# Causal mask of the self-attention row-maximum pass: mask tables, their load and copies, and the matmuls that apply them

A Trainium2 kernel in raw Bass, reviewed for correctness before it was run.

## The reference

~~~python
import numpy as np
import jax
import jax.numpy as jnp
def _softmax(x, axis=-1):
    return jax.nn.softmax(x, axis=axis)
def _gelu(x):
    return jax.nn.gelu(x, approximate=True)
def _silu(x):
    return jax.nn.silu(x)
def _sigmoid(x):
    return jax.nn.sigmoid(x)
def _layernorm(x, axis=-1, eps=1e-05):
    m = jnp.mean(x, axis=axis, keepdims=True)
    v = jnp.var(x, axis=axis, keepdims=True)
    return (x - m) / jnp.sqrt(v + eps)
def _scatter_add(tgt, idx, src, axis=0):
    return tgt.at[idx].add(src)
def _segment_sum(src, seg, n):
    return jax.ops.segment_sum(src, seg, n)
kernel_name = 'mk_decoder_postln_d1_seqx_r4_041e54'
def setup_inputs(seed: int=0):
    np.random.seed(seed)
    _w = jnp.asarray
    def _rec_inputs():
        import jax
        import jax.numpy as jnp
        _rk = jax.random.key(seed)
        x = 7.22e-05 + 1 * jax.random.normal(jax.random.fold_in(_rk, 1), (64, 128, 256), jnp.float32)
        _lenS = 128 - jax.random.randint(jax.random.fold_in(_rk, 7), (64,), 0, max(1, 128 // 4) + 1, jnp.int32)
        _lenS2 = 128 - jax.random.randint(jax.random.fold_in(_rk, 8), (64,), 0, max(1, 128 // 4) + 1, jnp.int32)
        _ctx_1024P = jax.random.normal(jax.random.fold_in(_rk, 11), (64, 16, 256), jnp.float32)
        _ctx_1024c = jax.random.dirichlet(jax.random.fold_in(_rk, 511), 0.3 * jnp.ones((16,), jnp.float32), (64, 128))
        _ctx_1024t = jnp.einsum('bsk,bkd->bsd', _ctx_1024c, _ctx_1024P)
        _ctx_1024t = _ctx_1024t * jax.lax.rsqrt(jnp.mean(jnp.square(_ctx_1024t)) + 1e-12) * 0.953939
        ctx_1024 = 4.13588e-05 + 0.999923 * (_ctx_1024t + 0.3 * jax.random.normal(jax.random.fold_in(_rk, 611), (64, 128, 256), jnp.float32))
        return (x, ctx_1024)
    x, ctx_1024 = _rec_inputs()
    def _L0_attn_setup():
        import jax, jax.numpy as jnp
        import numpy as np
        NUM_HEADS = 16
        N_EMBD = 256
        def alibi_bias(num_heads: int, seq_len: int) -> jnp.ndarray:
            pos = jnp.arange(seq_len, dtype=jnp.float32)
            dgrid = pos[None, :] - pos[:, None]
            slopes = 2.0 ** (-8.0 / num_heads * (jnp.arange(num_heads, dtype=jnp.float32) + 1.0))
            bias = slopes[:, None, None] * dgrid[None, :, :]
            return jnp.where(dgrid[None, :, :] > 0, -jnp.inf, bias)
        key = jax.random.key(seed)
        k1, k2, k3 = jax.random.split(key, 3)
        B, L, E = (2, 512, N_EMBD)
        x = jax.random.normal(k1, (B, L, E), dtype=jnp.float32)
        w_in = jax.random.normal(k2, (3 * E, E), dtype=jnp.float32) * 0.02
        w_out = jax.random.normal(k3, (E, E), dtype=jnp.float32) * 0.02
        return {'x': x, 'w_in': w_in, 'w_out': w_out}
    _L0_attn_all = _L0_attn_setup()
    _L0_attn_in = {k: v for k, v in _L0_attn_all.items() if k in ('w_in', 'w_out')}
    del _L0_attn_all
    def _L0_xattn_setup():
        import jax, jax.numpy as jnp
        import numpy as np
        B, S, D, H = (4, 512, 256, 16)
        DK = D // H
        def _split_heads(x):
            b, s, _ = x.shape
            return x.reshape(b, s, H, DK).transpose(0, 2, 1, 3)
        key = jax.random.key(seed)
        ks = jax.random.split(key, 8)
        scale = 1.0 / np.sqrt(D)
        return {'q': jax.random.normal(ks[0], (B, S, D), jnp.float32), 'k': jax.random.normal(ks[1], (B, S, D), jnp.float32), 'v': jax.random.normal(ks[2], (B, S, D), jnp.float32), 'Wq': jax.random.normal(ks[3], (D, D), jnp.float32) * scale, 'bq': jnp.zeros((D,), jnp.float32), 'Wk': jax.random.normal(ks[4], (D, D), jnp.float32) * scale, 'bk': jnp.zeros((D,), jnp.float32), 'Wv': jax.random.normal(ks[5], (D, D), jnp.float32) * scale, 'bv': jnp.zeros((D,), jnp.float32), 'Wo': jax.random.normal(ks[6], (D, D), jnp.float32) * scale, 'bo': jnp.zeros((D,), jnp.float32)}
    _L0_xattn_all = _L0_xattn_setup()
    _L0_xattn_in = {k: v for k, v in _L0_xattn_all.items() if k in ('Wq', 'bq', 'Wk', 'bk', 'Wv', 'bv', 'Wo', 'bo')}
    del _L0_xattn_all
    def _L0_ffn_setup():
        import jax, jax.numpy as jnp
        import numpy as np
        import math
        E = 8
        K = 2
        CF = 1.2
        D = 256
        H = 1024
        key = jax.random.key(seed)
        k0, k1, k2, k3 = jax.random.split(key, 4)
        B, T = (8, 512)
        x_btd = jax.random.normal(k0, (B, T, D), jnp.float32)
        Wr = jax.random.normal(k1, (D, E), jnp.float32) / np.sqrt(D)
        br = jnp.zeros((E,), jnp.float32)
        W1 = jax.random.normal(k2, (E, D, H), jnp.float32) / np.sqrt(D)
        b1 = jnp.zeros((E, H), jnp.float32)
        W2 = jax.random.normal(k3, (E, H, D), jnp.float32) / np.sqrt(H)
        b2 = jnp.zeros((E, D), jnp.float32)
        return dict(x_btd=x_btd, Wr=Wr, br=br, W1=W1, b1=b1, W2=W2, b2=b2)
    _L0_ffn_all = _L0_ffn_setup()
    _L0_ffn_in = {k: v for k, v in _L0_ffn_all.items() if k in ('Wr', 'br', 'W1', 'b1', 'W2', 'b2')}
    del _L0_ffn_all
    return {'x': x, 'ctx_1024': ctx_1024, 'L0_attn_w_in': _L0_attn_in['w_in'], 'L0_attn_w_out': _L0_attn_in['w_out'], 'L0_xattn_Wq': _L0_xattn_in['Wq'], 'L0_xattn_bq': _L0_xattn_in['bq'], 'L0_xattn_Wk': _L0_xattn_in['Wk'], 'L0_xattn_bk': _L0_xattn_in['bk'], 'L0_xattn_Wv': _L0_xattn_in['Wv'], 'L0_xattn_bv': _L0_xattn_in['bv'], 'L0_xattn_Wo': _L0_xattn_in['Wo'], 'L0_xattn_bo': _L0_xattn_in['bo'], 'L0_ffn_Wr': _L0_ffn_in['Wr'], 'L0_ffn_br': _L0_ffn_in['br'], 'L0_ffn_W1': _L0_ffn_in['W1'], 'L0_ffn_b1': _L0_ffn_in['b1'], 'L0_ffn_W2': _L0_ffn_in['W2'], 'L0_ffn_b2': _L0_ffn_in['b2']}
def reference(x, ctx_1024, L0_attn_w_in, L0_attn_w_out, L0_xattn_Wq, L0_xattn_bq, L0_xattn_Wk, L0_xattn_bk, L0_xattn_Wv, L0_xattn_bv, L0_xattn_Wo, L0_xattn_bo, L0_ffn_Wr, L0_ffn_br, L0_ffn_W1, L0_ffn_b1, L0_ffn_W2, L0_ffn_b2):
    import jax
    import jax.numpy as jnp
    def _L0_attn_ref(x, w_in, w_out):
        import jax, jax.numpy as jnp
        import numpy as np
        NUM_HEADS = 16
        N_EMBD = 256
        def alibi_bias(num_heads: int, seq_len: int) -> jnp.ndarray:
            pos = jnp.arange(seq_len, dtype=jnp.float32)
            dgrid = pos[None, :] - pos[:, None]
            slopes = 2.0 ** (-8.0 / num_heads * (jnp.arange(num_heads, dtype=jnp.float32) + 1.0))
            bias = slopes[:, None, None] * dgrid[None, :, :]
            return jnp.where(dgrid[None, :, :] > 0, -jnp.inf, bias)
        B, L, E = x.shape
        H = NUM_HEADS
        D = E // H
        qkv = jnp.einsum('ble,fe->blf', x, w_in)
        q, k, v = jnp.split(qkv, 3, axis=-1)
        def to_heads(t):
            return t.reshape(B, L, H, D).transpose(0, 2, 1, 3)
        q, k, v = (to_heads(q), to_heads(k), to_heads(v))
        scale = 1.0 / jnp.sqrt(jnp.asarray(D, dtype=x.dtype))
        scores = jnp.einsum('bhqd,bhkd->bhqk', q, k) * scale
        scores = scores + alibi_bias(H, L)[None]
        attn = jax.nn.softmax(scores, axis=-1)
        ctx = jnp.einsum('bhqk,bhkd->bhqd', attn, v)
        ctx = ctx.transpose(0, 2, 1, 3).reshape(B, L, E)
        return jnp.einsum('ble,fe->blf', ctx, w_out)
    def _L0_xattn_ref(q, k, v, Wq, bq, Wk, bk, Wv, bv, Wo, bo):
        import jax, jax.numpy as jnp
        import numpy as np
        B, S, D, H = (4, 512, 256, 16)
        DK = D // H
        def _split_heads(x):
            b, s, _ = x.shape
            return x.reshape(b, s, H, DK).transpose(0, 2, 1, 3)
        Q = _split_heads(q @ Wq + bq)
        K = _split_heads(k @ Wk + bk)
        V = _split_heads(v @ Wv + bv)
        scores = jnp.einsum('bhqd,bhkd->bhqk', Q, K)
        weights = jax.nn.softmax(scores, axis=-1)
        x = jnp.einsum('bhqk,bhkd->bhqd', weights, V)
        x = x.transpose(0, 2, 1, 3).reshape(q.shape[0], -1, D)
        return x @ Wo + bo
    def _L0_ffn_ref(x_btd, Wr, br, W1, b1, W2, b2):
        import jax, jax.numpy as jnp
        import numpy as np
        import math
        E = 8
        K = 2
        CF = 1.2
        D = 256
        H = 1024
        B, T, Dm = x_btd.shape
        N = B * T
        x = x_btd.reshape(N, Dm)
        cap = int(math.ceil(CF * N / E))
        probs = jax.nn.softmax(x @ Wr + br, axis=-1)
        gates, ids = jax.lax.top_k(probs, K)
        flat_ids = ids.reshape(-1)
        flat_g = gates.reshape(-1)
        M = N * K
        order = jnp.lexsort((-flat_g, flat_ids))
        s_ids = flat_ids[order]
        s_tok = (order // K).astype(jnp.int32)
        s_g = flat_g[order]
        counts = jnp.bincount(flat_ids, length=E)
        starts = jnp.concatenate([jnp.zeros((1,), counts.dtype), jnp.cumsum(counts)[:-1]])
        rank = jnp.arange(M) - starts[s_ids]
        valid = rank < cap
        pos = jnp.where(valid, s_ids * cap + rank, E * cap)
        disp_tok = jnp.zeros((E * cap + 1,), jnp.int32).at[pos].set(s_tok)[:E * cap]
        disp_g = jnp.zeros((E * cap + 1,), x.dtype).at[pos].set(s_g)[:E * cap]
        xg = x[disp_tok].reshape(E, cap, Dm)
        h = jax.nn.silu(jnp.einsum('ecd,edh->ech', xg, W1) + b1[:, None, :])
        out = jnp.einsum('ech,ehd->ecd', h, W2) + b2[:, None, :]
        gated = out * disp_g.reshape(E, cap, 1)
        y = jnp.zeros((N, Dm), x.dtype).at[disp_tok].add(gated.reshape(E * cap, Dm))
        return y.reshape(B, T, Dm)
    x = _layernorm(x + _L0_attn_ref(x, L0_attn_w_in, L0_attn_w_out), axis=-1)
    x = _layernorm(x + _L0_xattn_ref(x, ctx_1024, ctx_1024, L0_xattn_Wq, L0_xattn_bq, L0_xattn_Wk, L0_xattn_bk, L0_xattn_Wv, L0_xattn_bv, L0_xattn_Wo, L0_xattn_bo), axis=-1)
    x = _layernorm(x + _L0_ffn_ref(x, L0_ffn_Wr, L0_ffn_br, L0_ffn_W1, L0_ffn_b1, L0_ffn_W2, L0_ffn_b2), axis=-1)
    return x
_drawn_inputs = setup_inputs
def setup_inputs(seed=0):
    import zlib
    import numpy as np
    out = dict(_drawn_inputs(seed))
    spreads = {'L0_xattn_bq': (0.0, 0.1),
     'L0_xattn_bk': (0.0, 0.8),
     'L0_xattn_bv': (0.0, 0.1),
     'L0_xattn_bo': (0.0, 0.1),
     'L0_ffn_br': (0.0, 0.1),
     'L0_ffn_b1': (0.0, 0.317),
     'L0_ffn_b2': (0.0, 0.1)}
    factors = {}
    for name, (base, spread) in spreads.items():
        noise = np.random.default_rng([zlib.crc32(name.encode()), seed]).standard_normal(out[name].shape)
        drawn = base * np.exp(spread * noise) if base else spread * noise
        out[name] = jnp.asarray(drawn.astype(out[name].dtype))
    for name, factor in factors.items():
        out[name] = (out[name] * factor).astype(out[name].dtype)
    return out
~~~

## The kernel before

This version passed the check below.

Parts that the change does not touch are left out, as marked.

~~~python
import concourse.bass as bass
from concourse import mybir
from contextlib import ExitStack
FP32 = mybir.dt.float32
BF16 = mybir.dt.bfloat16
FP32R = mybir.dt.float32r
ALU = mybir.AluOpType
ACT = mybir.ActivationFunctionType
AX = mybir.AxisListType.X
P = 128
D = 256
H = 16
DK = D // H
NB = 4
G = NB * P
HALVES = D // P
HEADS_HALF = H // HALVES
VW = 32
EPS = 1e-5
def wait(eng, sem, value):
    if not isinstance(value, int) or value > 0:
        eng.wait_ge(sem, value)
def matmul3(nc, out, left, right, start, stop, pick_l, pick_r):
    for n, (a, b) in enumerate(((0, 0), (0, 1), (1, 0))):
        last = nc.tensor.matmul(out, pick_l(left, a), pick_r(right, b), start=(start and n == 0), stop=(stop and n == 2))
    return last
def attention_layers(nc, layer_groups, x_in, x_turned, ctx_turned, x1, x2_outs, w_self, w_cross, consts):
# ... lines 28 to 30 left out
    XB = 4
    tag = "at_"
    with ExitStack() as c:
        def sb(name, shape, dt=FP32):
            return c.enter_context(nc.sbuf_tensor(tag + name, shape, dt))
        def sem(name):
            return c.enter_context(nc.semaphore(tag + name))
# ... lines 38 to 54 left out
        sel = [sb(f"sel{i}", [P, HALVES, 2, P], BF16) for i in range(2)]
        mT = sb("mT", [P, 2, 2, P], BF16)
        ident = sb("ident", [P, P])
        ident_b = sb("ident_b", [P, P], BF16)
        mx = sb("mx", [P, 2, 16])
        fourth = sb("fourth", [P, 2, 4, P])
        m2 = sb("m2", [P, 2, 2, P], BF16)
        rden = sb("rden", [P, 2, 16])
        stats = sb("stats", [P, 2, 2, 6])
        mv = sb("mv", [P, 2, 2, 2])
        rstd = sb("rstd", [P, 2, 2])
        shift = sb("shift", [P, 2, 2])
        minus_half = sb("minus_half", [P, 2])
        q_scale = [sb(f"q_scale{i}", [P, 2]) for i in range(2)]
        q_shift = sb("q_shift", [P, HALVES, 2])
        past = sb("past", [P, 2, P], BF16)
        blocks = sb("blocks", [P, HALVES, 2, P], BF16)
        inside = sb("inside", [P, P], BF16)
        bq = sb("bq", [P, HALVES])
        bk = sb("bk", [P, HALVES])
        bv = sb("bv", [P, D])
        bo = sb("bo", [P, D])
        A = c.enter_context(nc.psum_tensor(tag + "A", [P, 4, 2, 2, P], FP32))
        B = [c.enter_context(nc.psum_tensor(f"{tag}B{i}", [P, G], FP32)) for i in range(2)]
        C = [c.enter_context(nc.psum_tensor(f"{tag}C{i}", [P, G], FP32)) for i in range(2)]
        w_in, small_in, table_in, w_ready, tables_ready, v_ready = (
            sem(n) for n in ("w_in", "small_in", "table_in", "w_ready", "tables_ready", "v_ready"))
        ident_in = sem("ident_in")
        wc_in, wc_hi, wc_ready, bias_in = sem("wc_in"), sem("wc_hi"), sem("wc_ready"), sem("bias_in")
        x_loaded = [sem(f"x_loaded{i}") for i in range(XB)]
        t_loaded = [sem(f"t_loaded{i}") for i in range(2)]
        y_stored = [sem(f"y_stored{i}") for i in range(4)]
        s_hi, s_lo = sem("s_hi"), sem("s_lo")
# ... lines 88 to 101 left out
        w_stage = y[:].rearrange("p u n d -> p (u n d)").rearrange("p (w t d) -> p w t d", w=4, t=HALVES)
        stage = pr[:].rearrange("p b i n a q -> p (b i n a q)")
        def cross(g):
            return g >= layer_groups
        def layer(g):
            return 1 if cross(g) else 0
        def tx(g, half):
            return 2 * (g - layer_groups) + half
        def stored_before(u):
            return sum(16 * (len(x2_outs) if cross(w // 2) else 1) for w in range(u % 4, u, 4))
        @block.sync
        def _(sp):
            def load_turned(g):
# ... lines 115 to 117 left out
                first = g % layer_groups * G
                src = (ctx_turned if cross(g) else x_turned)[:, first:first + G]
                sp.dma_start(turned[:, g % 2], src.rearrange("(t p) n -> p t n", p=P)).then_inc(t_loaded[g % 2], 16)
            def load_x(g):
# ... lines 122 to 126 left out
                first = g % layer_groups * G
                sp.dma_start(x[:, g % XB], (x1 if cross(g) else x_in)[first:first + G, :].rearrange("(b p) n -> p b n", p=P)).then_inc(x_loaded[g % XB], 16)
            def store(u):
                sp.wait_ge(y_ready, u + 1)
                first = u % (2 * layer_groups) * 2 * P
                for x_out in (x2_outs if cross(u // 2) else [x1]):
                    sp.dma_start(x_out[first:first + 2 * P, :].rearrange("(b p) n -> p b n", p=P),
                                 y[:, u % 4]).then_inc(y_stored[u % 4], 16)
            load_turned(0)
            for i, name in enumerate(("wq", "wk", "wv", "wo")):
                sp.dma_start(w_stage[:, i], w_self[name].rearrange("(t p) n -> p t n", p=P)).then_inc(w_in, 16)
            sp.dma_start(q_scale[0][:], consts["q_scale_self"]).then_inc(small_in, 16)
            sp.dma_start(ident[:], consts["ident"]).then_inc(ident_in, 16)
            sp.dma_start(stage[:, 2048:2560], consts["sel32_causal"]).then_inc(table_in, 16)
            sp.dma_start(stage[:, 2560:2688], consts["rows32_causal"]).then_inc(table_in, 16)
            sp.dma_start(stage[:, 2688:3200], consts["sel32"]).then_inc(table_in, 16)
            sp.dma_start(stage[:, 0:896], consts["past_tabs"]).then_inc(table_in, 16)
            load_x(0)
            load_turned(1)
            for g in range(1, XB - 1):
                load_x(g)
            for i, name in enumerate(("wq", "wk", "wv", "wo")):
                sp.dma_start(w_cross_in[:, i], w_cross[name].rearrange("(t p) n -> p t n", p=P)).then_inc(wc_in, 16)
            sp.dma_start(q_scale[1][:], consts["q_scale_cross"]).then_inc(bias_in, 16)
            sp.dma_start(bq[:], w_cross["bq"].rearrange("(t p) -> p t", p=P), allow_slow_non_contiguous=True).then_inc(bias_in, 16)
            sp.dma_start(bk[:], w_cross["bk"].rearrange("(t p) -> p t", p=P), allow_slow_non_contiguous=True).then_inc(bias_in, 16)
            sp.dma_start(bv[:], w_cross["bv"].rearrange("(a n) -> a n", a=1).to_broadcast([P, D])).then_inc(bias_in, 16)
            sp.dma_start(bo[:], w_cross["bo"].rearrange("(a n) -> a n", a=1).to_broadcast([P, D])).then_inc(bias_in, 16)
            for g in range(groups):
                if g + 2 < groups:
                    load_turned(g + 2)
                if g >= 1:
# ... lines 159 to 167 left out
        TABLES = 64
        BIASES = 80
        @block.tensor
        def _(pe):
            def source(g):
                return sT[:, g % 2]
            def turn_x(g, half):
# ... lines 175 to 178 left out
                for n in range(NB):
                    last = nc.tensor.matmul(b[:, n * P:(n + 1) * P], x[:, g % XB, n, half * P:(half + 1) * P], ident[:],
                                            start=True, stop=True, is_transpose=True)
                last.then_inc(tx_full, 1)
            def project_q(g, half):
                if half == 0:
                    if cross(g):
                        pe.wait_ge(tx_hi, tx(g, 1) + 1)
                        pe.wait_ge(tx_lo, tx(g, 1) + 1)
                    else:
                        pe.wait_ge(s_hi, g + 1)
                        pe.wait_ge(s_lo, g + 1)
                        if g >= 1:
                            pe.wait_ge(v_done, 2 * g)
                    if g == layer_groups:
                        pe.wait_ge(wc_ready, 1)
                else:
                    pe.wait_ge(q_done, 2 * g + 1)
                b = B[1]
                src = xT if cross(g) else source(g)
                for t in range(HALVES):
                    last = matmul3(nc, b[:, :], wq[layer(g)], src, t == 0, t == HALVES - 1,
# ... lines 201 to 203 left out
            def project_k(g, half):
                if half == 0:
# ... lines 206 to 209 left out
                    elif g == 1:
                        pe.wait_ge(v_done, 1)
                else:
                    pe.wait_ge(q_done, 2 * g + 2)
                b = B[half]
# ... lines 215 to 219 left out
            def project_v(g, i):
                if i == 0:
                    pe.wait_ge(k_done, 2 * g + 1)
                    if g >= 2:
                        pe.wait_ge(res_done, 2 * (g - 2) + 2)
                else:
                    pe.wait_ge(k_done, 2 * g + 2)
                b = B[i]
                for j in range(2):
                    n = 2 * i + j
                    for t in range(HALVES):
                        last = matmul3(nc, b[:, j * D:(j + 1) * D], source(g), wv[layer(g)], t == 0, t == HALVES - 1,
                                       lambda x_, a, t=t: x_[:, a, t, n * P:(n + 1) * P],
                                       lambda w_, a, t=t: w_[:, a, t, :])
                last.then_inc(v_full, 1)
            def maxima(k):
                g, np_, half = k // 4, k // 2 % 2, k % 2
                pe.wait_ge(q_done, 2 * g + half + 1)
                pe.wait_ge(k_done, 2 * g + half + 1)
                if k >= 2:
                    pe.wait_ge(exp_done, k - 1)
                qh = qp[:, g % 2, half].bitcast(BF16)
                kh = kt[:, g % 2, half].bitcast(BF16)
                causal = not cross(g)
                if causal:
                    for part in range(2):
                        for i in range(4):
                            rows = slice(32 * i, 32 * i + 32)
                            keys = (blocks[rows, half].unsqueeze(1).to_broadcast([32, 2, 2, P]) if part == 0 else
                                    inside[rows].unsqueeze(1).to_broadcast([32, 4, P]))
                            nc.tensor.matmul(A[:, i] if part == 0 else A[:, i].rearrange("p n a k -> p (n a) k"),
                                             past[rows, part, :], keys, start=(part == 0), stop=False, skip_group_check=True)
                for n in range(2):
                    tok = slice((2 * np_ + n) * 2 * P + 1, (2 * np_ + n + 1) * 2 * P, 2)
                    for a in range(2):
                        for i in range(4):
                            rows = slice(32 * i, 32 * i + 32)
                            last = nc.tensor.matmul(A[:, i, n, a, :], qh[rows, a, tok], kh[rows, tok],
                                                    start=(not causal and n == 0 and a == 0), stop=(n == 1 and a == 1),
                                                    skip_group_check=True)
                last.then_inc(max_full, 1)
            def turn_max(k):
                pe.wait_ge(m2_ready, k + 1)
                if k % 2 == 0 and k >= 2:
                    pe.wait_ge(o_copied, k - 1)
                elif k >= 3:
                    pe.wait_ge(t_done, k - 2)
                b = C[k % 2][:, :].bitcast(BF16)
                for n in range(2):
                    last = nc.tensor.matmul(b[:, n * P:(n + 1) * P], m2[:, k % 2, n, :], ident_b[:],
                                            start=True, stop=True, is_transpose=True)
                last.then_inc(mt_full, 1)
            def scores(k):
# ... lines 273 to 278 left out
                for n in range(2):
                    for a in range(2):
                        for i in range(4):
                            rows = slice(32 * i, 32 * i + 32)
                            nc.tensor.matmul(A[:, i, n, a, :], sel[layer(g)][rows, half, a, :], mT[rows, k % 2, n, :],
                                             start=(n == 0 and a == 0), stop=False, skip_group_check=True)
                for n in range(2):
                    tok = slice((2 * np_ + n) * P, (2 * np_ + n + 1) * P)
                    for i in range(4):
                        rows = slice(32 * i, 32 * i + 32)
                        last = nc.tensor.matmul(A[:, i, n, :, :], kt[rows, g % 2, half, tok], qp[rows, g % 2, half, :, tok],
                                                start=False, stop=(n == 1), skip_group_check=True)
                last.then_inc(score_full, 1)
            def weigh(k):
                g, np_, half = k // 4, k // 2 % 2, k % 2
                pe.wait_ge(exp_done if cross(g) else sel_done, k + 1)
                pe.wait_ge(v_done, 2 * g + np_ + 1)
                pe.wait_ge(mt_done, min(k + 2 - (k + 1) % 2, sets))
                wait(pe, o_copied, k)
                b = C[0]
                for n in range(2):
                    for quad in range(2):
                        for j in range(4):
                            last = nc.tensor.matmul(b[32 * j:32 * j + VW, (2 * n + quad) * P:(2 * n + quad + 1) * P],
                                                    v[:, g % 2, 2 * np_ + n, half * HEADS_HALF + 4 * quad + j, :],
                                                    pr[:, k % 2, 2 * quad + j // 2, n, j % 2, :], start=True, stop=True)
                last.then_inc(o_full, 1)
            def set_back(k):
# ... lines 307 to 313 left out
                for m in range(4):
                    last = nc.tensor.matmul(b[:, m * P:(m + 1) * P], oq[:, k % 2, m * P:(m + 1) * P], ident[:],
                                            start=True, stop=True, is_transpose=True)
                last.then_inc(t_full, 1)
            def output_back(u):
                pe.wait_ge(t_done, 2 * u + 2)
                b = C[1]
                for half in range(HALVES):
                    for n in range(2):
                        m = 2 * half + n
                        last = nc.tensor.matmul(b[:, m * P:(m + 1) * P], on[:, u % 2, n, half * P:(half + 1) * P], ident[:],
                                                start=True, stop=True, is_transpose=True)
                last.then_inc(ot_full, 1)
            def output(u):
                pe.wait_ge(ot_lo, u + 1)
                g = u // 2
                if u % 2 == 0:
# ... lines 331 to 333 left out
                    if g >= 1:
                        pe.wait_ge(res_done, u)
                else:
                    pe.wait_ge(res_done, u)
                    if g + 2 < groups:
# ... lines 339 to 515 left out
        def _(dve):
# ... lines 517 to 520 left out
            def take_v(g, i):
# ... lines 522 to 524 left out
                nc.vector.tensor_tensor(v[:, g % 2, 2 * i:2 * i + 2, :, 0:DK],
                                        B[i][:, :].rearrange("p (n h d) -> p n h d", n=2, h=H),
                                        bv[:, :].rearrange("p (h d) -> p h d", h=H).unsqueeze(1).to_broadcast([P, 2, H, DK]),
                                        ALU.add).then_inc(v_done, 1)
            def reduce_max(k):
# ... lines 530 to 536 left out
                if k >= 2:
                    dve.wait_ge(mt_full, k - 1)
                rows = m2[:, k % 2].rearrange("p n (i r) -> p n i r", i=4)
                top = mx[:, k % 2, :].rearrange("p (i n a) -> p n i a", i=4, n=2)
                nc.vector.tensor_copy(rows[:, :, :, 0:2], top).then_inc(split_hi, 1)
                dve.wait_ge(split_hi, k + 1)
                nc.vector.tensor_tensor(rows[:, :, :, 2:4], top, rows[:, :, :, 0:2], ALU.subtract).then_inc(m2_ready, 1)
            def take_max(k):
                dve.wait_ge(mt_full, k + 1)
# ... lines 546 to 549 left out
            def normalise_set(k):
# ... lines 551 to 560 left out
                out = on[:, u % 2, :, half * P:(half + 1) * P].rearrange("p n (h d) -> p n h d", d=DK)
                nc.vector.tensor_tensor(out, b[:, :, :, 0:DK], den.unsqueeze(3).to_broadcast([P, 2, HEADS_HALF, DK]),
                                        ALU.mult).then_inc(t_done, 1)
            def rest_o(u):
# ... lines 565 to 568 left out
            def residual(u):
                g, np_ = divmod(u, 2)
                dve.wait_ge(out_full, u + 1)
                if cross(g):
                    dve.wait_ge(xr_ready, g - layer_groups + 1)
                else:
                    dve.wait_ge(x_loaded[g % XB], 16 * (g // XB + 1))
                if u >= 4:
# ... lines 577 to 591 left out
                    ins = nc.vector.bn_aggr(mv[:, u % 2, n, :], stats[:, u % 2, n, :])
                ins.then_inc(stats_done, 1)
            nc.vector.memset(v[:, :, :, :, DK + 1:VW], 0.0)
            nc.vector.memset(v[:, :, :, :, DK:DK + 1], 1.0).then_inc(v_ready, 1)
            dve.wait_ge(w_in, 64)
            for i, wt in enumerate((wq, wk, wv, wo)):
                ins = nc.vector.tensor_copy(wt[0][:, 0], w_stage[:, i])
            ins.then_inc(hi_done, 1)
            dve.wait_ge(hi_done, 1)
            for i, wt in enumerate((wq, wk, wv, wo)):
                ins = nc.vector.tensor_tensor(wt[0][:, 1], w_stage[:, i], wt[0][:, 0].bitcast(FP32), ALU.subtract)
            ins.then_inc(w_ready, 1)
            dve.wait_ge(ident_in, 16)
            nc.vector.tensor_copy(ident_b[:], ident[:])
            dve.wait_ge(table_in, TABLES)
            nc.vector.tensor_copy(past[:].rearrange("p c q -> p (c q)"), stage[:, 0:256])
            nc.vector.tensor_copy(blocks[:].rearrange("p t a k -> p (t a k)"), stage[:, 256:768])
            nc.vector.tensor_copy(inside[:], stage[:, 768:896])
            for b in range(2):
                nc.vector.tensor_copy(m2[:, b], stage[:, 2560:2688].unsqueeze(1).to_broadcast([P, 2, P]))
            nc.vector.tensor_copy(sel[1][:].rearrange("p t a k -> p (t a k)"), stage[:, 2688:3200])
            nc.vector.tensor_copy(sel[0][:].rearrange("p t a k -> p (t a k)"), stage[:, 2048:2560]).then_inc(tables_ready, 1)
            dve.wait_ge(tables_ready, 1)
            reduce_max(0)
            for k in range(sets):
                g, s = divmod(k, 4)
                more = g + 1 < groups
                if k % 2 == 0:
                    take_max(k)
                if k + 1 < sets:
                    reduce_max(k + 1)
                if k >= 2:
                    normalise_set(k - 2)
# ... lines 625 to 648 left out
        def _(pool):
# ... lines 650 to 653 left out
            def add_bias(g):
                pool.wait_ge(tx_full, tx(g, 1) + 1)
                nc.gpsimd.tensor_tensor(x[:, g % XB], x[:, g % XB], bo[:, :].unsqueeze(1).to_broadcast([P, NB, D]), ALU.add).then_inc(xr_ready, 1)
            def clear_future(k):
                pool.wait_ge(exp_done, k + 1)
# ... lines 659 to 671 left out
            def split_cross():
# ... lines 673 to 680 left out
                pool.wait_ge(bias_in, BIASES)
                nc.gpsimd.tensor_tensor(q_shift[:], bq[:].unsqueeze(2).to_broadcast([P, HALVES, 2]),
                                        q_scale[1][:].unsqueeze(1).to_broadcast([P, HALVES, 2]), ALU.mult).then_inc(made, 1)
            source_lo(0)
            source_lo(1)
# ... lines 686 to 703 left out
E = 8
HID = 1024
HT = HID // P
BITS = 30
BITS_TURN = 5
def logits_block(nc, tiles, rows_dram, sum_dram, wr_dram, br_dram, ident_dram, logits):
    groups = tiles // NB
    LOADS = 4
    with ExitStack() as c:
        ident = c.enter_context(nc.sbuf_tensor("lg_ident", [P, P], FP32))
        wr = c.enter_context(nc.sbuf_tensor("lg_wr", [P, HALVES, E], FP32))
        wr_s = c.enter_context(nc.sbuf_tensor("lg_wr_s", [P, HALVES, 2, E], FP32R))
        br = c.enter_context(nc.sbuf_tensor("lg_br", [2 * E, 1], FP32))
        zero = c.enter_context(nc.sbuf_tensor("lg_zero", [P, D + E], FP32))
        x2 = c.enter_context(nc.sbuf_tensor("lg_x2", [P, LOADS, NB, D], FP32))
        xT = c.enter_context(nc.sbuf_tensor("lg_xT", [P, 2, 2, HALVES, G], FP32R))
        lT = c.enter_context(nc.sbuf_tensor("lg_lT", [2 * E, 2, G], FP32))
        tb = [c.enter_context(nc.psum_tensor(f"lg_T{i}", [P, G], FP32)) for i in range(4)]
        lb = [c.enter_context(nc.psum_tensor(f"lg_L{i}", [2 * E, G], FP32)) for i in range(2)]
        bb = [c.enter_context(nc.psum_tensor(f"lg_B{i}", [P, NB, 2, E], FP32)) for i in range(2)]
        const_in = c.enter_context(nc.semaphore("lg_const_in"))
        x_loaded = [c.enter_context(nc.semaphore(f"lg_x_loaded{i}")) for i in range(LOADS)]
        br_made = c.enter_context(nc.semaphore("lg_br_made"))
        wr_hi = c.enter_context(nc.semaphore("lg_wr_hi"))
        wr_ready = c.enter_context(nc.semaphore("lg_wr_ready"))
        zero_made = c.enter_context(nc.semaphore("lg_zero_made"))
        zeroed = c.enter_context(nc.semaphore("lg_zeroed"))
        t_full = c.enter_context(nc.semaphore("lg_t_full"))
        a_copied = c.enter_context(nc.semaphore("lg_a_copied"))
        d_copied = c.enter_context(nc.semaphore("lg_d_copied"))
        l_full = c.enter_context(nc.semaphore("lg_l_full"))
        l_done = c.enter_context(nc.semaphore("lg_l_done"))
        b_full = c.enter_context(nc.semaphore("lg_b_full"))
        b_done = c.enter_context(nc.semaphore("lg_b_done"))
# ... lines 738 to 832 left out
def route_block(nc, tiles, cap, logits, rows_dram, ids, first_weights, consts):
    LT = -(-cap // P)
    ROWS = E * LT
    dump = ROWS * P
    BATCH = 16
    Q = 2 * tiles
    CH = P // E
    F = tiles * P // CH
    TJ = F // P
    with ExitStack() as c:
        def sb(name, shape, dt=FP32):
            return c.enter_context(nc.sbuf_tensor("rt_" + name, shape, dt))
        def sem(name):
            return c.enter_context(nc.semaphore("rt_" + name))
# ... lines 847 to 894 left out
        bi = c.enter_context(nc.psum_tensor("rt_I", [P, 2, ROWS], FP32))
        bt = c.enter_context(nc.psum_tensor("rt_T", [P, G], FP32))
        bc = c.enter_context(nc.psum_tensor("rt_C", [P, 8], FP32))
# ... lines 898 to 907 left out
        def _(sp):
            for dst, name in ((ident, "ident"), (same, "same_expert"), (before, "before"), (ebase, "ebase"), (iota8, "iota8"),
                              (iota_row, "iota_row"), (lane, "lane"), (dummy, "dummy_row")):
                sp.dma_start(dst[:], consts[name]).then_inc(const_in, 16)
            sp.dma_start(w1_in[:], consts["w1"][0:1].rearrange("a (t p) n -> p (a t) n", p=P)).then_inc(w_in, 16)
            sp.dma_start(w2_in[:], consts["w2"][0:1].rearrange("a (t p) n -> p (a t) n", p=P)).then_inc(w_in, 16)
            sp.wait_ge(gates_made, 1)
            sp.dma_start(rows_dram[0:tiles * P, D:D + E].rearrange("(t p) e -> p t e", p=P), gate_rows[:]).then_inc(gates_stored, 16)
# ... lines 916 to 926 left out
        def _(pe):
# ... lines 928 to 933 left out
            with pe.Fori(0, BITS // BITS_TURN) as turn:
                for k in range(BITS_TURN):
                    pe.wait_ge(counted, turn * BITS_TURN + (k + 1))
                    nc.tensor.matmul(bc[:, 0:1], same[:], cnt[:], start=True, stop=True).then_inc(total, 1)
            pe.wait_ge(routed, 3)
            nc.tensor.matmul(bc[:, 2:4], before[:], tot[:], start=True, stop=True)
            nc.tensor.matmul(bc[:, 4:6], same[:], tot[:], start=True, stop=True).then_inc(pe_done, 1)
            pe.wait_ge(routed, 4)
            for j in range(TJ):
# ... lines 943 to 1066 left out
def experts_block(nc, cap, rows_dram, ids, first_weights, sum_dram, w, consts):
    LT = -(-cap // P)
    NC = 3
# ... lines 1070 to 1074 left out
    W = max(widths)
    UP = 4
    HR = 4
    XG = 4
    AHEAD = XG - 1
    assert LT % 2 == 0 and W <= G
    with ExitStack() as c:
        def sb(name, shape, dt=FP32):
            return c.enter_context(nc.sbuf_tensor("ex_" + name, shape, dt))
        def sem(name):
            return c.enter_context(nc.semaphore("ex_" + name))
# ... lines 1086 to 1100 left out
        T = [c.enter_context(nc.psum_tensor(f"ex_T{i}", [P, G], FP32)) for i in range(2)]
        U = [c.enter_context(nc.psum_tensor(f"ex_U{i}", [P, G], FP32)) for i in range(UP)]
        Dn = [c.enter_context(nc.psum_tensor(f"ex_D{i}", [P, D], FP32)) for i in range(2)]
# ... lines 1104 to 1144 left out
        def _(sp):
            sp.dma_start(ident[:], consts["ident"]).then_inc(ident_in, 16)
            def load_w(e):
                ix = bass.ds(e, 1)
                sp.dma_start(w1_in[:], w["w1"][ix].rearrange("a (t p) n -> p (a t) n", p=P)).then_inc(w_in, 16)
                sp.dma_start(w2_in[:], w["w2"][ix].rearrange("a (t p) n -> p (a t) n", p=P)).then_inc(w_in, 16)
            def load_small(e, j):
                ix = bass.ds(e, 1)
                sp.dma_start(b1[:, j], w["b1"][ix].rearrange("a (t p) -> p (a t)", p=P),
                             allow_slow_non_contiguous=True).then_inc(small_in, 16)
                sp.dma_start(b2[:, j], w["b2"][ix].to_broadcast([P, D])).then_inc(small_in, 16)
                sp.dma_start(mask[:, j], consts["expert_mask"][ix].to_broadcast([P, E])).then_inc(small_in, 16)
            load_small(0, 0)
            def body(e, j, ch):
# ... lines 1159 to 1254 left out
        def _(dve):
            def gates_of(e, j, ch):
# ... lines 1257 to 1264 left out
                nc.vector.tensor_tensor(chosen[:, 0:nt, :], xg[:, xg_of(s), 0:nt, D:D + E],
                                        mask[:, j, :].unsqueeze(1).to_broadcast([P, nt, E]), ALU.mult).then_inc(chosen_ready, 1)
                dve.wait_ge(chosen_ready, s + 1)
                nc.vector.tensor_reduce(gate[:, ch, 0:nt], chosen[:, 0:nt, :], AX, ALU.add).then_inc(gate_ready, 1)
# ... lines 1269 to 1286 left out
            def take_o(e, j, ch):
# ... lines 1288 to 1296 left out
                for b, (_, n) in enumerate(tiles_of[ch]):
                    dve.wait_ge(d_done, tiles_before(e, ch) + b + 1)
                    nc.vector.tensor_scalar(o[0:n, pr, b, :], raw[0:n, b, :], gate[0:n, ch, b:b + 1], None,
                                            ALU.mult).then_inc(o_ready, 1)
            nc.vector.memset(xg[:, :, parts[-1] - 1, :], 0.0).then_inc(cleared, 1)
            rest_w(0, 0, 0)
            rest_w(0, 0, 1)
# ... lines 1304 to 1318 left out
        def _(pool):
# ... lines 1320 to 1330 left out
            def scatter(s):
                e, ch = divmod(s, NC)
                pr = s % 2
                for b, (_, n) in enumerate(tiles_of[ch]):
# ... lines 1335 to 1340 left out
                    at = starts[ch] + b
                    nc.gpsimd.indirect_dma_start(sum_dram, bass.IndirectOffsetOnAxis(ap=ids[0:n, e, at:at + 1], axis=0),
                                                 o[0:n, pr, b, :], None, bounds_check=sum_dram.shape[0] - 1,
                                                 compute_op=ALU.add).then_inc(added[pr], 16)
# ... lines 1345 to 1354 left out
def norm_block(nc, tiles, sum_dram, out_dram):
    groups = tiles // NB
    with ExitStack() as c:
        def sb(name, shape, dt=FP32):
            return c.enter_context(nc.sbuf_tensor("nm_" + name, shape, dt))
        def sem(name):
            return c.enter_context(nc.semaphore("nm_" + name))
# ... lines 1362 to 1382 left out
        def _(pool):
            nc.gpsimd.memset(minus_half[:], -0.5).then_inc(made, 1)
            pool.wait_ge(made, 1)
            for g in range(groups):
                ts = slice(g * NB, (g + 1) * NB)
                pool.wait_ge(stats_done, g + 1)
                nc.gpsimd.tensor_scalar(shift[:, ts], mv[:, ts, 0], -1.0, None, ALU.mult)
# ... lines 1390 to 1414 left out
def decoder_layer(nc, ins, out):
# ... lines 1416 to 1418 left out
    x1 = nc.dram_tensor("x1", [tokens, D], FP32, kind="Internal").ap()
    rows = nc.dram_tensor("rows", [tokens + P, D + E], FP32, kind="Internal").ap()
    total = nc.dram_tensor("total", [tokens + P, D], FP32, kind="Internal").ap()
    attention_layers(nc, groups, ins["x"], ins["x_turned"], ins["ctx_turned"], x1, [rows[:, 0:D], total],
                     {k: ins["attn_" + k] for k in ("wq", "wk", "wv", "wo")},
                     {k: ins["xattn_" + k] for k in ("wq", "wk", "wv", "wo", "bq", "bk", "bv", "bo")}, ins)
    moe(nc, tokens, cap, ins, rows, total, out)
def moe(nc, tokens, cap, ins, rows, total, out):
    tiles = tokens // P
    with ExitStack() as c:
        logits = c.enter_context(nc.sbuf_tensor("logits", [P, tiles, E], FP32))
        ids = c.enter_context(nc.sbuf_tensor("ids", [P, E, -(-cap // P)], I32))
        w1_in = c.enter_context(nc.sbuf_tensor("w1_in", [P, HALVES, HID], FP32))
        w2_in = c.enter_context(nc.sbuf_tensor("w2_in", [P, HT, D], FP32))
        w_in = c.enter_context(nc.semaphore("w_in"))
        logits_block(nc, tiles, rows, total, ins["wr"], ins["br"], ins["ident"], logits)
        route_block(nc, tiles, cap, logits, rows, ids, (w1_in, w2_in, w_in), ins)
        experts_block(nc, cap, rows, ids, (w1_in, w2_in, w_in), total, {k: ins[k] for k in ("w1", "w2", "b1", "b2")}, ins)
    norm_block(nc, tiles, total, out)
def tables(tokens):
    import numpy as np
    cap = -(-tokens * 12 // (10 * E))
    pos = np.arange(P)
    slopes = (2.0 ** (-8.0 / H * (np.arange(H, dtype=np.float32) + 1.0))).astype(np.float32)
    lane = pos % 32
    span = 6
    sel = np.zeros((P, HALVES, 2, P), np.float32)
    for a in range(2):
        sel[(lane == a) | (lane == 2 + a), :, a, :] = -1.0
    sel_causal = sel.copy()
    for half in range(HALVES):
        for a in range(2):
            for i in range(4):
                rest = slopes[half * HEADS_HALF + 2 * i + a] * pos.astype(np.float32)
                for j in range(3):
                    bits = rest.astype(np.float32).view(np.uint32)
                    part = (bits & np.uint32(0xFFFF0000)).view(np.float32)
                    sel_causal[32 * i + 4 + j, half, a, :] = part
                    rest = rest - part
    rows_causal = np.zeros((P, P), np.float32)
    rows_causal[:, (lane >= 4) & (lane < 7)] = 1.0
    for j in range(-(-P // span)):
        for i in range(4):
            sel_causal[32 * i + 7 + j, :, :, :] = pos // span == j
            rows_causal[:, 32 * i + 7 + j] = np.where(j > pos // span, -1e30, 0.0)
    own = (pos[:, None] % (2 * DK) // DK == np.arange(2)[None, :]).astype(np.float32)
    step = 4
    past = np.zeros((P, 2, P), np.float32)
    blocks = np.zeros((P, HALVES, 2, P), np.float32)
    inside = np.zeros((P, P), np.float32)
    spread = 13.0
    for i in range(4):
        for j in range(1, P // step):
            past[32 * i + j, 0, :] = np.where(j > pos // step, -1e30, 0.0)
            blocks[32 * i + j] = pos // step == j
        past[32 * i, 0, :] = 1.0
        for half in range(HALVES):
            for a in range(2):
                blocks[32 * i, half, a, :] = slopes[half * HEADS_HALF + 2 * i + a] * pos
        for j in range(P // step):
            own_block = pos // step == j
            past[32 * i + j, 1, :] = np.where(own_block, -10.0 ** (16 - spread * (pos % step)), 0.0)
            inside[32 * i + j, :] = np.where(own_block, 10.0 ** (spread * (pos % step) - 18), 0.0)
    past_tabs = np.concatenate([past.reshape(P, -1), blocks.reshape(P, -1), inside], axis=1)
    ch = P // E
    same = (pos[:, None] // ch == pos[None, :] // ch).astype(np.float32)
    before = same * (pos[:, None] < pos[None, :])
    slots = -(-cap // P) * P
    ebase = (pos // ch * slots - E * slots).astype(np.float32).reshape(P, 1)
    iota8 = np.tile(np.arange(E, dtype=np.float32) - E, (P, 1))
    return {"ident": np.eye(P, dtype=np.float32), "sel32": sel.reshape(P, G),
            "sel32_causal": sel_causal.reshape(P, G), "rows32": np.zeros((P, P), np.float32), "rows32_causal": rows_causal,
            "q_scale_self": own * DK ** -0.5, "q_scale_cross": own,
            "past_tabs": past_tabs.astype(np.float32), "same_expert": same,
            "before": before.astype(np.float32), "ebase": ebase, "iota8": iota8.astype(np.float32),
            "iota_row": np.tile(np.arange(P, dtype=np.float32), (P, 1)), "lane": pos.astype(np.float32).reshape(P, 1),
            "dummy_row": (tokens + P + pos).astype(np.float32).reshape(P, 1), "expert_mask": np.eye(E, dtype=np.float32)}
def kernel(**inputs):
    import numpy as _np
# ... lines 1498 to 1503 left out
    arrays = {
        "x": a["x"].reshape(b * s, d), "x_turned": a["x"].reshape(b * s, d).T, "ctx_turned": a["ctx_1024"].reshape(b * s, d).T,
        "attn_wq": w_in[0:d].T, "attn_wk": w_in[d:2 * d].T, "attn_wv": w_in[2 * d:3 * d].T,
        "attn_wo": a["L0_attn_w_out"].T,
# ... lines 1508 to 1511 left out
        "w2": a["L0_ffn_W2"], "b2": a["L0_ffn_b2"], **tables(b * s)}
    nc = _bacc.Bacc("TRN2", target_bir_lowering=False, num_devices=1)
    ins, feed = {}, {}
    for name, v in arrays.items():
        v = _np.ascontiguousarray(v)
        feed["in_" + name] = v
        ins[name] = nc.dram_tensor("in_" + name, v.shape, _mybir.dt.from_np(v.dtype), kind="ExternalInput").ap()
    out = nc.dram_tensor("out", (b * s, d), _mybir.dt.float32, kind="ExternalOutput").ap()
    decoder_layer(nc, ins, out)
    r = _run(nc, [feed], core_ids=[0])
    return _np.asarray(r.results[0]["out"]).reshape(b, s, d)
~~~

## The change

The row-maximum pass of the causal self-attention adds its mask and ALiBi term by matmul. It used two K=32 matmuls per bank, one for later key blocks and one inside the query's own block. With key blocks of nine positions, the ALiBi row, the later-block rows and the own-block rows all fit in one group of 32 rows. One matmul per bank then does the work of two, the `inside` table disappears, and `past` and the staged table shrink.

~~~diff
--- before.py
+++ after.py
@@ -66,11 +66,10 @@
         shift = sb("shift", [P, 2, 2])
         minus_half = sb("minus_half", [P, 2])
         q_scale = [sb(f"q_scale{i}", [P, 2]) for i in range(2)]
         q_shift = sb("q_shift", [P, HALVES, 2])
-        past = sb("past", [P, 2, P], BF16)
+        past = sb("past", [P, P], BF16)
         blocks = sb("blocks", [P, HALVES, 2, P], BF16)
-        inside = sb("inside", [P, P], BF16)
         bq = sb("bq", [P, HALVES])
         bk = sb("bk", [P, HALVES])
         bv = sb("bv", [P, D])
         bo = sb("bo", [P, D])
@@ -139,9 +138,9 @@
             sp.dma_start(ident[:], consts["ident"]).then_inc(ident_in, 16)
             sp.dma_start(stage[:, 2048:2560], consts["sel32_causal"]).then_inc(table_in, 16)
             sp.dma_start(stage[:, 2560:2688], consts["rows32_causal"]).then_inc(table_in, 16)
             sp.dma_start(stage[:, 2688:3200], consts["sel32"]).then_inc(table_in, 16)
-            sp.dma_start(stage[:, 0:896], consts["past_tabs"]).then_inc(table_in, 16)
+            sp.dma_start(stage[:, 0:640], consts["past_tabs"]).then_inc(table_in, 16)
             load_x(0)
             load_turned(1)
             for g in range(1, XB - 1):
                 load_x(g)
@@ -241,15 +240,12 @@
                 qh = qp[:, g % 2, half].bitcast(BF16)
                 kh = kt[:, g % 2, half].bitcast(BF16)
                 causal = not cross(g)
                 if causal:
-                    for part in range(2):
-                        for i in range(4):
-                            rows = slice(32 * i, 32 * i + 32)
-                            keys = (blocks[rows, half].unsqueeze(1).to_broadcast([32, 2, 2, P]) if part == 0 else
-                                    inside[rows].unsqueeze(1).to_broadcast([32, 4, P]))
-                            nc.tensor.matmul(A[:, i] if part == 0 else A[:, i].rearrange("p n a k -> p (n a) k"),
-                                             past[rows, part, :], keys, start=(part == 0), stop=False, skip_group_check=True)
+                    for i in range(4):
+                        rows = slice(32 * i, 32 * i + 32)
+                        nc.tensor.matmul(A[:, i], past[rows, :], blocks[rows, half].unsqueeze(1).to_broadcast([32, 2, 2, P]),
+                                         start=True, stop=False, skip_group_check=True)
                 for n in range(2):
                     tok = slice((2 * np_ + n) * 2 * P + 1, (2 * np_ + n + 1) * 2 * P, 2)
                     for a in range(2):
                         for i in range(4):
@@ -603,11 +599,10 @@
             ins.then_inc(w_ready, 1)
             dve.wait_ge(ident_in, 16)
             nc.vector.tensor_copy(ident_b[:], ident[:])
             dve.wait_ge(table_in, TABLES)
-            nc.vector.tensor_copy(past[:].rearrange("p c q -> p (c q)"), stage[:, 0:256])
-            nc.vector.tensor_copy(blocks[:].rearrange("p t a k -> p (t a k)"), stage[:, 256:768])
-            nc.vector.tensor_copy(inside[:], stage[:, 768:896])
+            nc.vector.tensor_copy(past[:], stage[:, 0:128])
+            nc.vector.tensor_copy(blocks[:].rearrange("p t a k -> p (t a k)"), stage[:, 128:640])
             for b in range(2):
                 nc.vector.tensor_copy(m2[:, b], stage[:, 2560:2688].unsqueeze(1).to_broadcast([P, 2, P]))
             nc.vector.tensor_copy(sel[1][:].rearrange("p t a k -> p (t a k)"), stage[:, 2688:3200])
             nc.vector.tensor_copy(sel[0][:].rearrange("p t a k -> p (t a k)"), stage[:, 2048:2560]).then_inc(tables_ready, 1)
@@ -1461,26 +1456,26 @@
         for i in range(4):
             sel_causal[32 * i + 7 + j, :, :, :] = pos // span == j
             rows_causal[:, 32 * i + 7 + j] = np.where(j > pos // span, -1e30, 0.0)
     own = (pos[:, None] % (2 * DK) // DK == np.arange(2)[None, :]).astype(np.float32)
-    step = 4
-    past = np.zeros((P, 2, P), np.float32)
+    step = 9
+    parts = -(-P // step)
+    past = np.zeros((P, P), np.float32)
     blocks = np.zeros((P, HALVES, 2, P), np.float32)
-    inside = np.zeros((P, P), np.float32)
-    spread = 13.0
+    spread = 9.0
     for i in range(4):
-        for j in range(1, P // step):
-            past[32 * i + j, 0, :] = np.where(j > pos // step, -1e30, 0.0)
-            blocks[32 * i + j] = pos // step == j
-        past[32 * i, 0, :] = 1.0
+        past[32 * i, :] = 1.0
         for half in range(HALVES):
             for a in range(2):
                 blocks[32 * i, half, a, :] = slopes[half * HEADS_HALF + 2 * i + a] * pos
-        for j in range(P // step):
+        for j in range(1, parts):
+            past[32 * i + j, :] = np.where(j > pos // step, -1e30, 0.0)
+            blocks[32 * i + j] = pos // step == j
+        for j in range(parts):
             own_block = pos // step == j
-            past[32 * i + j, 1, :] = np.where(own_block, -10.0 ** (16 - spread * (pos % step)), 0.0)
-            inside[32 * i + j, :] = np.where(own_block, 10.0 ** (spread * (pos % step) - 18), 0.0)
-    past_tabs = np.concatenate([past.reshape(P, -1), blocks.reshape(P, -1), inside], axis=1)
+            past[32 * i + parts + j, :] = np.where(own_block, -10.0 ** (37 - spread * (pos % step)), 0.0)
+            blocks[32 * i + parts + j] = np.where(own_block, 10.0 ** (spread * (pos % step) - 37), 0.0)
+    past_tabs = np.concatenate([past, blocks.reshape(P, -1)], axis=1)
     ch = P // E
     same = (pos[:, None] // ch == pos[None, :] // ch).astype(np.float32)
     before = same * (pos[:, None] < pos[None, :])
     slots = -(-cap // P) * P
~~~

## The check

The check is the build for the chip, then a run in the instruction-level simulator with its race detector on. The run must end, and the outputs must be finite and agree with the reference within bounds. The ways it can end:

A. it passes
B. a data race: two accesses to the same memory (SBUF, PSUM or DRAM) that nothing orders, a PSUM bank conflict among them
C. a semaphore race: a wait that different increments can meet, or an increment or clear that is not ordered with a wait and can change what the wait sees
D. deadlock or hang: instructions wait on each other for ever, whether the build finds the cycle, the simulator stops, or the run times out
E. NaN or inf turns up in an output or on the way
F. wrong values: finite, but they differ from the reference by more than the check allows
G. a read of memory that was never written or still holds another tile's data, or an access out of bounds
H. the build refuses the kernel: no space, an operand or instruction that the hardware rules do not allow, or a check of the builder such as low-precision accumulation
I. the chip stops the program with an error

## The review, before the run

**Row budget.** `step = 9` gives `parts = 15`. Row 0 of each group of 32 holds ALiBi, rows 1 to 14 mask later blocks, and rows 15 to 29 act inside the own block. Rows 30 and 31 stay zero. Nothing overlaps and K=32 suffices.

**Layout.** `past` is [128,128] and `blocks` flattens to 512 columns, so `past_tabs` is [128,640]. The DMA writes `stage[:, 0:640]`. The copies read `0:128` and `128:640`, which matches the concatenation order. The other tables start at column 2048. Every tile element that is read has been written.

**Semaphores.** There are still four `table_in` DMAs of 16, against `TABLES = 64`. `tables_ready` still rides on the last VectorE copy, after `past` and `blocks`. `max_full`, `exp_done` and `m2_ready` counts are untouched, because the removed matmuls carried no increment. No new race or deadlock appears.

**PSUM.** `A[:, i]` is 2·2·128 = 512 fp32, one bank per row group. The mask matmul has `start=True` over the whole bank, and the q·k matmuls have `start=False` when causal. By the Trainium skill's "PSUM — Partial Sum Buffer", the first one resets the written bits and overwrites, and the later ones accumulate. The second mask matmul was not needed for that. The four row groups use four different banks.

**Operand rules.** `past[rows, :]` is [32,128]. The moving operand is the same [32,2,2,128] broadcast that the old first part used. SBUF use falls.

**Mask between blocks.** Key block j > q//9 gets -1e30·1, which is finite. Block 0 never lies in the future. The ALiBi row is unchanged.

**Mask inside the own block.** The factors are `-10.0 ** (37 - spread * (pos % step))` and `10.0 ** (spread * (pos % step) - 37)` with `spread = 9.0`. The first has magnitude 1e37 down to 1e-35, and the second runs from 1e-37 to 1e35. Each fits bf16 and fp32 as a normal number.

The product is -10^(9·(k−q)):
- k=q gives about -1. The maximum can be about 1 too low, so an exponential can reach about e, which is harmless because the softmax divides it out.
- k=q+1 gives -1e9, which is ample. The next three give -1e18, -1e27 and -1e36.
- k=q+5 gives -1e45, and k=q+8 gives -1e72. Both lie beyond the fp32 limit of about 3.4e38.

So the matmul puts -inf into PSUM for every own-block pair with k−q ≥ 5. That is 4+3+2+1 = 10 pairs per full block, and 140 elements of each 128×128 score matrix. It happens in `maxima(0)` already and does not depend on the input data.

The old table gave -10^(-2+13·(k−q)) with k−q ≤ 3, so its largest product was -1e37 and it stayed finite. The new exponents keep the factors in range but not their product.

**What the -inf does afterwards.** No operand is infinite, so 0·inf cannot occur. There is no +inf, so adding q·k cannot make NaN. Each row keeps its finite diagonal, so the maximum reduction returns a finite number. `m2`, `mT` and the later score pass never see the -inf. The `scores` pass has its own tables with `span = 6` and -1e30 and is unchanged. If non-finite intermediates are tolerated, the final values should agree.

A check that intermediates are finite would stop at the first mask matmul, or at the reduction that reads that bank. The smallest repair is a spread of about 4.5, which gives about -3e4 at k=q+1 and -1e36 at k=q+8.

The place that deserves the least trust is the pair of own-block table lines together with `spread = 9.0`.

Chances: A 0.42, B 0.01, C 0.01, D 0.01, E 0.50, F 0.03, G 0.01, H 0.01, I 0.00.

Forecast: E

## The result

The version produced NaN or inf.

~~~text
NonfiniteError: unnamed has 140 nonfinite elements, 0.8544921875%
~~~

## Why

The fault is in the rewritten own-block tables: `spread = 9.0`, with `-10.0 ** (37 - spread * (pos % step))` in `past` and `10.0 ** (spread * (pos % step) - 37)` in `blocks`, under `step = 9`.

Each factor is finite. With `pos % step` from 0 to 8, the first has magnitude 1e37 down to 1e-35, and the second runs from 1e-37 up to 1e35. The mask matmul multiplies them. For a query q and a key k in the same block, the 37s cancel and the product is -10^(9·(k−q)).

At k−q = 4 this is -1e36, which is finite. At k−q = 5 it is -1e45, below the fp32 limit of about -3.4e38, so PSUM receives -inf. At k−q = 8 it is -1e72.

The message fits this count exactly. A full block of nine has 4, 3, 2 and 1 pairs with k−q equal to 5, 6, 7 and 8, which is 10 pairs. The 128 positions hold 14 full blocks and one block of two positions, which contributes none. That gives 140. The percentage confirms the matrix size: 140 / 0.008544921875 is 16384, or 128×128.

The tables before the change combined `step = 4`, `spread = 13.0` and offsets of 16 and -18. Their product was -10^(13·(k−q) − 2), at most 1e37 in magnitude at k−q = 3. With nine positions per block, spread 9.0 and offsets that cancel, the largest exponent became 72.

The reported array has 16384 elements. The whole output of one mask matmul, `A[:, i]`, has 128×512 elements and would show 560 non-finite ones, the same percentage but another count. A 128×128 array fits the output `A[:, i, n, a, :]` of the q·k matmuls, which accumulate onto the mask. The message calls the array only "unnamed", so the evidence does not settle which instruction the check stopped at, or whether it looks at part of a larger output.

No repair is shown. The smallest one that the evidence supports is `spread = 4.5` with the rest kept (not run). The product is then -10^(4.5·(k−q)):
- On the diagonal it is -1, as now.
- At k−q = 1 it is about -3.2e4. Inside a block the ALiBi term differs by at most about 0.71·8 ≈ 5.7, so this is ample unless scaled q·k scores in a row differ by tens of thousands.
- At k−q = 8 it is -1e36, and 36 is the largest exponent.

The factor in `past` runs from 1e37 at position 0 down to 10 at position 8, and the one in `blocks` from 1e-37 up to 0.1, so they remain normal numbers. This removes the infinity itself and does not merely quiet the check. At `step = 9`, any positive spread with 8·spread below about 38.5 keeps the product finite.

The placement of the rows in the group of 32, the single `start=True` matmul per bank, the shorter DMA and the changed copy slices do not produce the non-finite values. The run stopped before any output was compared, so it does not show whether the rest of the change gives the right values.

## On a chip

Probably only the checker objects: each row keeps a finite diagonal, no operand is infinite, and the later `scores` pass uses its own finite tables, so a maximum over the row should come out finite. This rests on the code alone; part of `reduce_max` is left out, and nothing shown says what the chip's matmul stores when an fp32 product overflows.

## The review in hindsight

The review forecast E and named the cause. The step that decided it was to multiply the two table factors instead of stopping at their ranges: "The new exponents keep the factors in range but not their product." From that it counted "140 elements of each 128×128 score matrix", which is the number in the message.

One detail was too sure: "A check that intermediates are finite would stop at the first mask matmul, or at the reduction that reads that bank." The mask matmul writes 512 columns per partition, so its whole output would have shown 560 non-finite elements. The reported 140 of 16384 fits a 128×128 q·k output, a candidate that the review did not list, although `A[:, i, n, a, :]` gives its shape.

The repair that it proposed, a spread of about 4.5, still follows from the arithmetic (not run).

## What to carry to other kernels

When a mask is made as a product of two tables, check the exponent of the product over every index pair, not only the range of each table. A larger block raises the largest index difference, so in tables of this form spread times (step − 1), plus the offsets, must stay below about 38.5, the power of ten of the fp32 limit. A -inf that a later maximum would discard still fails a check for finite intermediates, and comparing the reported count and percentage with hand-counted pairs helps to find the source.
